# A change to a kernel

A Trainium2 kernel in raw Bass. Each change is traced through the code before it is run; then its result is given, and at the end why.

## The inputs

From the reference program:

~~~python
kernel_name = 'mk_gnn_ffn_d1_gnn_r8_44c12b'
~~~

The reference program's inputs, by name, type and shape:

~~~text
x: float32 [6250, 256]
src: int32 [106250]
dst: int32 [106250]
edge_type_400: int32 [106250]
L0_gnn_rel1: float32 [400, 256]
L0_gnn_W_in1: float32 [256, 256]
L0_gnn_W_out1: float32 [256, 256]
L0_gnn_W_loop1: float32 [256, 256]
L0_gnn_b1: float32 [256]
L0_gnn_rel2: float32 [400, 256]
L0_gnn_W_in2: float32 [256, 256]
L0_gnn_W_out2: float32 [256, 256]
L0_gnn_W_loop2: float32 [256, 256]
L0_gnn_b2: float32 [256]
L0_gnn_res: float32 [1]
L0_gnn_mu_w: float32 [256, 256]
L0_gnn_mu_b: float32 [256]
L0_ffn_Wr: float32 [256, 8]
L0_ffn_br: float32 [8]
L0_ffn_W1: float32 [8, 256, 512]
L0_ffn_b1: float32 [8, 512]
L0_ffn_W2: float32 [8, 512, 256]
L0_ffn_b2: float32 [8, 256]
L0_ffn_gamma: float32 [256]
L0_ffn_beta: float32 [256]
~~~

## The kernel

This version passes the check below. Parts that the changes do not touch are left out, as marked.

~~~python
from contextlib import ExitStack
import concourse.bass as bass
from concourse import mybir
ALU = mybir.AluOpType
ACT = mybir.ActivationFunctionType
F32 = mybir.dt.float32
I32 = mybir.dt.int32
U32 = mybir.dt.uint32
F32R = mybir.dt.float32r
AX_X = mybir.AxisListType.X
ds = bass.ds
P = 128
NODES, DIM = 6250, 256
DC = DIM // P
CHUNK = 2 * P
CHUNKS = -(-NODES // CHUNK)
NODES_PAD = CHUNKS * CHUNK
LAST_PARTS = -(-(NODES - (CHUNKS - 1) * CHUNK) // P)
EDGES = 106250
HALF = EDGES // 2
GROUP = 4
RING = 16
GROUPS_IN_RING = RING // GROUP
TILES_HALF = -(-HALF // (P * RING)) * RING
TILES = 2 * TILES_HALF
GROUPS = TILES // GROUP
STEPS = TILES // RING
WIN = 80
PAIRS = GROUPS // 2
assert PAIRS % 2 == 0 and GROUPS_IN_RING == 4
HOT_ACT = 2
CLEAR_AT = 32
WINDOWS = -(-NODES // WIN)
ACC_W = NODES_PAD
assert NODES - 1 + WIN <= ACC_W
FAR = 16384
RELS = 400
TYPE_ROWS = GROUPS // 2
assert TYPE_ROWS <= P
# ... lines 40 to 46 stand in the diff
TOP = 2
EPS = 1e-5
DEEP = 4
BUFS = 4
CAPACITY = float(-(-NODES * 5 // (4 * EXPERTS)))
def wait_past(eng, sem, value):
    if not isinstance(value, int) or value > 0:
        eng.wait_ge(sem, value)
def wait_apart(eng, sem, value, passed):
    if not isinstance(value, int) or value > 0:
        eng.wait_ge(sem, value)
        eng.sem_inc(passed, 1)
def over_chunks(eng, *stages, ring=2, deep=None):
    unroll = deep or ring
    def turn(c, step, q):
        for lag, stage in stages:
            if not isinstance(c, int) or 0 <= c - lag < CHUNKS:
                place = [(q - lag) % ring, unroll // ring * step + (q - lag) // ring]
                if deep:
                    place += [(q - lag) % deep, step + (q - lag) // deep]
                stage(c - lag, *place)
    last = max(lag for lag, _ in stages)
    apart = 2 if deep else 1 - -last // ring
    for c in range(apart * unroll):
        turn(c, c // unroll, c % unroll)
    with eng.Fori(apart, CHUNKS // unroll) as i:
        for q in range(unroll):
            turn(unroll * i + q, i, q)
    for c in range(CHUNKS // unroll * unroll, CHUNKS + last):
        turn(c, c // unroll, c % unroll)
class Scope:
    def __init__(self, nc, ctx, name):
        self.nc, self.ctx, self.name = nc, ctx, name
# ... lines 80 to 88 left out
    def sem(self, name):
        self.sems.append(self.nc.alloc_semaphore(f"{self.name}_{name}"))
        return self.sems[-1]
# ... lines 92 to 103 left out
def phase_setup(nc, K, x, dst_tiles, src_tiles, res, emb, types):
    with ExitStack() as ctx:
        s = Scope(nc, ctx, "set")
        dst_i = s.sb("dst_i", [P, TILES], I32)
        types_i = s.sb("types_i", [P, 2 * GROUP * P], I32)
# ... lines 109 to 134 left out
        chain = s.sem("chain")
# ... lines 136 to 169 left out
        def _(pool):
            pool.memset(K["ident"][:], 0.0).then_inc(consts, 1)
            pool.memset(K["ones_r"][:].bitcast(F32), 1.0).then_inc(consts, 1)
            pool.iota(K["type_of"][:], [[P, RCHUNKS]], base=0, channel_multiplier=1,
# ... lines 174 to 184 left out
            def inverse_deviation(c, b, n):
                pool.wait_ge(mv_done, 2 * c + 2)
                wait_past(pool, emb_late, c + 1 - BUFS)
                pool.tensor_tensor(rstd[:, b], mv[:, b, :, 1], K["eps"][:], ALU.add).then_inc(rstd_done, 1)
                pool.tensor_tensor(minus_mean[:, b], mv[:, b, 1, 0:1], minus_one[:], ALU.mult).then_inc(turned_round, 1)
# ... lines 190 to 193 left out
                pool.tensor_tensor(minus_mean[:, b], minus_mean[:, b], rstd[:, b, 1:2], ALU.mult).then_inc(centred, 1)
# ... lines 195 to 201 left out
        def _(dve):
            def lowest_and_highest(c, *place):
                if isinstance(c, int) and c == 1:
                    dve.wait_ge(tables, 1)
                    dve.scalar_tensor_tensor(real[:], K["dst"][:], float(FAR), K["dst"][:],
                                             ALU.is_lt, ALU.mult).then_inc(chain, 1)
                    dve.tensor_reduce(reach[:, 0], K["dst"][:].rearrange("p (g t) -> p g t", t=2 * GROUP), AX_X,
                                      ALU.min).then_inc(reached, 1)
                    dve.wait_ge(chain, 1)
                    dve.tensor_reduce(reach[:, 1], real[:].rearrange("p (g t) -> p g t", t=2 * GROUP), AX_X,
                                      ALU.max).then_inc(reached, 1)
            def of_all_rows(c, *place):
                if isinstance(c, int) and c == 5:
                    dve.wait_ge(reach_turned, 1)
                    for h, op in enumerate((ALU.min, ALU.max)):
                        dve.tensor_reduce(ends[0:PAIRS, h:h + 1], turned[0:PAIRS, h], AX_X, op).then_inc(ends_done, 1)
                    for h, sign in enumerate((-1.0, 1.0)):
                        dve.wait_ge(ends_done, h + 1)
                        dve.tensor_scalar(spread[0:PAIRS, h], K["ident"][0:PAIRS, 0:PAIRS], ends[0:PAIRS, h:h + 1], sign,
                                          ALU.mult, ALU.mult).then_inc(spread_done, 1)
            def edge_tables(c, *place):
                if not isinstance(c, int) or c != 3:
                    return
                dve.wait_ge(widened, 1)
                dve.tensor_copy(span[:], gmax).then_inc(chain, 1)
                dve.tensor_tensor(K["dst_rel"][:].rearrange("p (g t) -> p g t", t=2 * GROUP),
                                  K["dst"][:].rearrange("p (g t) -> p g t", t=2 * GROUP),
                                  minus_gmin.unsqueeze(2).to_broadcast([P, PAIRS, 2 * GROUP]), ALU.add).then_inc(chain, 1)
                dve.tensor_tensor(acc_at[:], half_at[:], minus_gmin, ALU.subtract).then_inc(chain, 1)
                dve.tensor_copy(K["half_at"][:], half_at[:]).then_inc(chain, 1)
                dve.wait_ge(chain, 2)
                dve.tensor_tensor(span[:], span[:], minus_gmin, ALU.add).then_inc(chain, 1)
                dve.wait_ge(chain, 4)
                dve.tensor_copy(K["acc_at"][:], acc_at[:]).then_inc(chain, 1)
                dve.wait_ge(chain, 6)
# ... lines 237 to 245 stand in the diff
                dve.wait_ge(x_in[d], 16 * (m + 1))
                for j in range(2):
                    dve.bn_stats(stats[:, b, j], x_rows[:, d, j]).then_inc(stats_done, 1)
                wait_past(dve, emb_late, c + 1 - BUFS)
                for j in range(2):
                    wait_apart(dve, stats_done, 2 * c + 1 + j, passed)
                    dve.bn_aggr(mv[:, b, j], stats[:, b, j]).then_inc(mv_done, 1)
            def normalize(c, b, n, d, m):
                dve.wait_ge(rstd_done, 2 * c + 2)
                wait_past(dve, stored[b], 16 * n)
                wait_past(dve, tr_done, c + 1 - BUFS)
                dve.tensor_scalar(e_rows[:, b, 0], x_rows[:, d, 0], mv[:, b, 0, 0:1],
                                  rstd[:, b, 0:1], ALU.subtract, ALU.mult).then_inc(emb_done, 1)
            dve.wait_ge(consts, 9)
            over_chunks(dve, (0, moments), (1, normalize), (0, lowest_and_highest), (0, of_all_rows), (6, edge_tables),
                        ring=BUFS, deep=2 * BUFS)
        @block.tensor
        def _(pe):
            pe.wait_ge(consts, 9)
            def transpose(c, b, n):
                pe.wait_ge(emb_late, c + 1)
                wait_past(pe, copied, c + 1 - BUFS)
                for k in range(DC):
                    for j in range(2):
                        ins = pe.transpose(tr[b][:, k, j * P:(j + 1) * P],
                                           e_rows[:, b, j, k * P:(k + 1) * P], K["ident"][:])
                ins.then_inc(tr_done, 1)
            def turn_reach(c, *place):
                if isinstance(c, int) and c == 2:
                    pe.wait_ge(reached, 2)
                    for h in range(2):
                        ins = pe.transpose(turned[0:PAIRS, h], reach[:, h], K["ident"][:])
                    ins.then_inc(reach_turned, 1)
# ... lines 279 to 313 left out
            if not isinstance(g, int) or 0 <= g < GROUPS:
                stage(g, (q - lag) % GROUPS_IN_RING, step)
    apart = 2 if rolled else STEPS
    for i in range(apart):
        for q in range(GROUPS_IN_RING):
            turn(i, q)
    if rolled:
        with eng.Fori(apart, STEPS) as i:
            for q in range(GROUPS_IN_RING):
                turn(i, q)
    for t in range(max(lag for lag, _ in stages)):
        turn(STEPS + t // GROUPS_IN_RING, t % GROUPS_IN_RING)
def phase_edges(nc, K, layer, nodes, rel, nodes_t, matrices):
    first = layer == 0
    with ExitStack() as ctx:
        s = Scope(nc, ctx, f"edge{layer}")
        rel_hi = s.sb("rel_hi", [P, RCHUNKS, DIM], F32R)
        rel_lo = s.sb("rel_lo", [P, FULL, DIM], F32R)
        pick = s.sb("pick", [P, P], F32R)
        hot = s.sb("hot", [P, 2, RCHUNKS, GROUP * P], F32R)
        w_raw = K["work"][:].rearrange("p a b f -> p (a b f)")
        xg = [w_raw.rearrange("p (t d) -> p t d", d=DIM), s.sb("xg", [P, RING // 2, DIM])[:]]
        rel_sb = xg[1][:, RING // 2 - RCHUNKS:, :]
        m_hi = s.sb("m_hi", [P, 2, GROUP, DIM + 2], F32R)
        m_lo = s.sb("m_lo", [P, 2, GROUP, DIM], F32R)
        sel = s.sb("sel", [P, GROUPS_IN_RING, GROUP * WIN + P - WIN], F32R)
        sums_sb = s.sb("sums_sb", [WIN, 2, DIM + 2])
        shifted = s.sb("shifted", [P, GROUP])
        win_base = s.sb("win_base", [P, 1])
        rg = [s.ps(f"rg{b}", [P, GROUP, DIM]) for b in range(2)]
        typ = [s.ps(f"typ{b}", [P, GROUP * P]) for b in range(2)]
        small = [s.ps(f"small{b}", [P, 512]) for b in range(2)]
        sums = [v[:, 0:DIM + 2] for v in small]
# ... lines 347 to 353 stand in the diff
        typ_done = s.sem("typ_done")
        gathered = [s.sem(f"gathered{q}") for q in range(GROUPS_IN_RING)]
        hot_done = s.sem("hot_done")
        distances = s.sem("distances")
        hot_act = s.sem("hot_act")
        rel_done = s.sem("rel_done")
        rel_tile = s.sem("rel_tile")
        messages = s.sem("messages")
        hi_done = s.sem("hi_done")
        lo_done = s.sem("lo_done")
        filled = s.sem("filled")
        summed = s.sem("summed")
        sums_copied = s.sem("sums_copied")
        turned = s.sem("turned")
        added = s.sem("added")
        win_step = s.sem("win_step")
        win_selected = s.sem("win_selected")
        win_summed = s.sem("win_summed")
        win_added = s.sem("win_added")
        passed = s.sem("passed")
        matrices_in = s.sem("matrices_in")
        if first:
            columns_out = s.sem("columns_out")
            cleared = s.sem("cleared")
        block = ctx.enter_context(nc.Block())
        @block.sync
# ... lines 380 to 390 stand in the diff
                                 columns(K, chunks).rearrange("p c k n -> p c (k n)")).then_inc(columns_out, 16)
            sp.wait_ge(messages, GROUPS - 2)
            for k, matrix in enumerate(matrices):
                sp.dma_start(w_raw[:, k * DC * DIM:(k + 1) * DC * DIM].rearrange("p (c m) -> p c m", c=DC),
                             matrix.rearrange("(c p) m -> p c m", p=P)).then_inc(matrices_in, 16)
            sp.wait_ge(matrices_in, 16 * len(matrices))
            if first:
                sp.wait_ge(columns_out, 16 * CHUNKS // 5)
        @block.gpsimd
        def _(pool):
            def gather(g, q, i):
                if isinstance(g, int) and g == GROUPS_IN_RING - 1:
                    pool.wait_ge(rel_split, 3)
                for t in range(GROUP):
                    if t < GROUP - 1:
                        wait_past(pool, rel_tile, (GROUP - 1) * (g - 2) + t + 1)
                    else:
                        wait_past(pool, rel_done, g - 1)
                    at = K["src"][:, GROUP * g + t:GROUP * g + t + 1]
                    pool.indirect_dma_start(xg[q // 2][:, GROUP * (q % 2) + t, :], None, nodes,
                                            bass.IndirectOffsetOnAxis(ap=at, axis=0)).then_inc(gathered[q], 16)
            over_groups(pool, (0, gather))
        @block.scalar
        def _(act):
            def high(g, q, i):
                act.wait_ge(messages, g + 1)
                act.copy(m_hi[:, q % 2, :, 0:DIM], rg[q % 2][:]).then_inc(hi_done, 1)
            def distance(g, q, i):
                act.wait_ge(typ_done, g + 1)
                for c in range(HOT_ACT):
                    act.activation(hot[:, q % 2, c], typ[q % 2][:], ACT.Abs,
                                   bias=K["minus_type"][:, c:c + 1]).then_inc(distances, 1)
            def one_hot(g, q, i):
                for c in range(HOT_ACT):
                    act.wait_ge(distances, HOT_ACT * g + c + 1)
                    ins = act.activation(hot[:, q % 2, c], hot[:, q % 2, c].bitcast(F32), ACT.Relu,
                                         bias=1.0, scale=-1.0)
                ins.then_inc(hot_act, 1)
            def copy_sums(g, q, i):
                if q % 2 == 1:
                    act.wait_ge(summed, g // 2 + 1)
                    act.copy(sums_sb[:, q // 2], sums[q // 2][0:WIN, :]).then_inc(sums_copied, 1)
            def clear(c):
                if c == 0:
                    act.wait_ge(columns_out, 16 * CHUNKS // 5)
                act.copy(K["acc"][:, ds(ACC_W + c * CHUNK, CHUNK), :], K["zeros"][:]).then_inc(cleared, 1)
            def clear_one(g, q, i):
                if first and CLEAR_AT <= g < CLEAR_AT + CHUNKS:
                    clear(g - CLEAR_AT)
            def later(stage):
                def run(g, q, i):
                    if not isinstance(g, int) or g > 0:
                        stage(g, q, i)
                return run
            distance(0, 0, 0)
            one_hot(0, 0, 0)
            widest = act.value_load(K["span"][0:1, 0:1], min_val=0, max_val=2 * FAR)
            with act.If(widest >= WIN):
                if first:
                    for c in range(CHUNKS):
                        clear(c)
                over_groups(act, (0, later(distance)), (2, high), (0, later(one_hot)), rolled=True)
            with act.Else():
# ... lines 454 to 460 stand in the diff
                for c in range(HOT_ACT, RCHUNKS):
                    ins = dve.tensor_scalar(hot[:, q % 2, c], typ[q % 2][:], K["type_of"][:, c:c + 1], None,
                                            ALU.is_equal)
                ins.then_inc(hot_done, 1)
            def one_hot_later(g, q, i):
                if not isinstance(g, int) or g > 0:
                    one_hot(g, q, i)
            def message(g, q, i):
                at = slice(GROUP * (q % 2), GROUP * (q % 2 + 1))
                dve.wait_ge(gathered[q], 16 * GROUP * (i + 1))
                dve.wait_ge(rel_done, g + 1)
                dve.tensor_tensor(rg[q % 2][:], xg[q // 2][:, at, :], rg[q % 2][:], ALU.mult).then_inc(messages, 1)
            def low(g, q, i):
                dve.wait_ge(hi_done, g + 1)
                dve.tensor_tensor(m_lo[:, q % 2], rg[q % 2][:], m_hi[:, q % 2, :, 0:DIM].bitcast(F32),
                                  ALU.subtract).then_inc(lo_done, 1)
            def select(out, dst):
                return dve.tensor_tensor(out, K["node_iota"][:].unsqueeze(1).to_broadcast([P, GROUP, WIN]),
                                         dst.unsqueeze(2).to_broadcast([P, GROUP, WIN]), ALU.is_equal)
            def add(b, base, acc_at):
                part = K["acc"][:, ds(acc_at, WIN), :]
                ins = dve.tensor_tensor(part, part, sums_t[b][:, 0:DC, :].rearrange("p k n -> p n k"), ALU.add)
                if first:
                    part = K["deg"][:, ds(base, WIN)]
                    ins = dve.tensor_tensor(part, part, sums_t[b][:, DC, :], ALU.add)
                return ins
            def short():
                def one_window(g, q, i):
                    select(sel_at(q, 0, GROUP * WIN).rearrange("p (t n) -> p t n", n=WIN),
                           K["dst_rel"][:, ds(GROUP * g, GROUP)])
                def add_window(g, q, i):
                    if q % 2 == 0:
                        return
                    p = g // 2
                    half_at = 0 if p < PAIRS // 2 else ACC_W
                    acc_at = dve.value_load(K["acc_at"][0:1, p:p + 1], min_val=half_at, max_val=half_at + ACC_W - WIN)
                    dve.wait_ge(turned, p + 1)
                    wait_past(dve, added, p)
                    if first and p == PAIRS // 2:
                        dve.wait_ge(cleared, CHUNKS)
                    add(q // 2, acc_at - half_at, acc_at).then_inc(added, 1)
                over_groups(dve, (2, message), (2, one_window), (4, add_window), (2, low), (0, one_hot_later))
            def long():
                dve.sem_inc(win_added, 1)
                if first:
                    dve.wait_ge(cleared, CHUNKS)
                def pick_row(g, q, i):
                    if q % 2 == 0:
                        wait_past(dve, typ_done, g)
                        wait_past(dve, picked, 2 * i + q // 2)
                        dve.tensor_copy(pick[0:TYPE_ROWS], K["ident"][0:TYPE_ROWS, ds(2 * i + q // 2, 1)]
                                        .to_broadcast([TYPE_ROWS, P])).then_inc(picked, 1)
                def all_windows(g, q, i):
                    half_at = dve.value_load(K["half_at"][0:1, ds(2 * i + q // 2, 1)], min_val=0, max_val=ACC_W)
                    dve.memset(win_base[:], -float(WIN)).then_inc(win_step, 1)
                    with dve.Fori(0, WINDOWS) as w:
                        dve.wait_ge(win_step, g * (2 * WINDOWS + 1) + 2 * w + 1)
                        dve.tensor_scalar(win_base[:], win_base[:], float(WIN), None, ALU.add).then_inc(win_step, 1)
                        dve.wait_ge(win_step, g * (2 * WINDOWS + 1) + 2 * w + 2)
                        dve.tensor_scalar(shifted[:], K["dst"][:, ds(GROUP * g, GROUP)], win_base[:, 0:1], None,
                                          ALU.subtract).then_inc(win_step, 1)
                        dve.wait_ge(win_step, g * (2 * WINDOWS + 1) + 2 * w + 3)
                        select(sel_at(q, 0, GROUP * WIN).rearrange("p (t n) -> p t n", n=WIN),
                               shifted[:]).then_inc(win_selected, 1)
                        dve.wait_ge(win_summed, g * WINDOWS + w + 1)
                        add(0, w * WIN, half_at + w * WIN).then_inc(win_added, 1)
                over_groups(dve, (0, pick_row), (2, message), (2, low), (0, one_hot_later), (3, all_windows),
# ... lines 528 to 540 stand in the diff
            widest = dve.value_load(K["span"][0:1, 0:1], min_val=0, max_val=2 * FAR)
            with dve.If(widest >= WIN):
                long()
            with dve.Else():
                short()
        @block.tensor
        def _(pe):
            def spread_types(g, q, i):
                if isinstance(g, int):
                    row = K["ident_r"][0:TYPE_ROWS, g // 2:g // 2 + 1].to_broadcast([TYPE_ROWS, P])
                else:
                    pe.wait_ge(picked, 2 * i + q // 2 + 1)
                    row = pick[0:TYPE_ROWS, :]
                pe.matmul(typ[q % 2][:], row, K["typ"][0:TYPE_ROWS, q % 2 * GROUP * P:(q % 2 + 1) * GROUP * P],
                          start=True, stop=True).then_inc(typ_done, 1)
            def spread_later(g, q, i):
                if not isinstance(g, int) or g > 1:
                    spread_types(g, q, i)
            def relation_rows(g, q, i):
                if isinstance(g, int) and g == 0:
                    pe.wait_ge(rel_split, 3)
# ... lines 562 to 575 stand in the diff
                    for t in range(GROUP):
                        lhs = sel_at(q, t, P)
                        pe.matmul(sums[q // 2][:], lhs, m_hi[:, q % 2, t, :], start=(q % 2 == 0 and t == 0), stop=False)
                        ins = pe.matmul(sums[q // 2][:, 0:DIM], lhs, m_lo[:, q % 2, t, :], start=False,
                                        stop=(q % 2 == 1 and t == GROUP - 1))
                    if q % 2 == 1:
                        ins.then_inc(summed, 1)
                def turn_over(g, q, i):
                    if q % 2 == 0:
                        return
                    pe.wait_ge(sums_copied, g // 2 + 1)
                    for k in range(DC):
                        ins = pe.transpose(sums_t[q // 2][:, k, :], sums_sb[:, q // 2, k * P:(k + 1) * P],
                                           K["ident"][0:WIN, 0:WIN])
                    if first:
                        ins = pe.transpose(sums_t[q // 2][:, DC, :],
                                           sums_sb[:, q // 2, DIM:DIM + 1].to_broadcast([WIN, P]),
                                           K["ident"][0:WIN, 0:WIN])
                    ins.then_inc(turned, 1)
                over_groups(pe, (4, one_window), (2, relation_rows), (0, spread_later), (4, turn_over))
            def long():
                def sum_window(q):
                    for k in range(DC):
                        for part in (m_hi, m_lo):
                            for t in range(GROUP):
                                ins = pe.matmul(sums_t[0][:, k, :], part[:, q % 2, t, k * P:(k + 1) * P],
                                                sel_at(q, t, WIN), start=(part is m_hi and t == 0),
                                                stop=(part is m_lo and t == GROUP - 1))
                    if first:
                        for t in range(GROUP):
                            ins = pe.matmul(sums_t[0][:, DC, :], K["ones_r"][:], sel_at(q, t, WIN),
                                            start=(t == 0), stop=(t == GROUP - 1))
                    return ins
# ... lines 609 to 624 left out
def phase_dense(nc, K, layer, prev_t, next_t, next_rows, b, tail=None):
    first = layer == 0
    with ExitStack() as ctx:
# ... lines 628 to 632 left out
        rows = work[:, 1].rearrange("p b (j d) -> p b j d", j=2)
# ... lines 634 to 645 left out
        halves = [slice(k * n_mat * DC * DIM // 2, (k + 1) * n_mat * DC * DIM // 2) for k in range(2)]
# ... lines 647 to 701 left out
        def part(k, c):
            return K["ln_parts"][:, k, ds(c, 1)].rearrange("p o k n -> p (o k) n")
        block = ctx.enter_context(nc.Block())
        def low_part(eng, h, c, b):
            eng.wait_ge(scaled_hi, 2 * c + h + 1)
            wait_past(eng, lin_done, c - 1)
            eng.tensor_tensor(scaled[1][:, b, h], sums(h, c).rearrange("p n k -> p k n"),
                              scaled[0][:, b, h].bitcast(F32), ALU.subtract).then_inc(scaled_lo[h], 1)
        @block.sync
        def _(sp):
# ... lines 712 to 726 left out
            def store_rows(c, b, n, d, m):
                sp.wait_ge(rows_done, c + 1)
                sp.dma_start(rows_of(next_rows, c), rows[:, b]).then_inc(rows_out[b], 16)
            def store_x2(c, b, n, d, m):
# ... lines 731 to 733 left out
                sp.dma_start(rows_of(xl_dram, c, parts(c)), rows[:, b, 0:parts(c)]).then_inc(rows_out[b], 16)
# ... lines 735 to 749 left out
        def _(pool):
            def previous_low(c, b, n, d, m):
                pool.wait_ge(prev_hi, c + 1)
                wait_past(pool, lin_done, c - 1)
                pool.tensor_tensor(prev_parts[1][:, b], prev[:, d], prev_parts[0][:, b].bitcast(F32),
                                   ALU.subtract).then_inc(prev_lo, 1)
# ... lines 756 to 762 left out
            def inverse_deviation(c, b, n, d, m):
                pool.wait_ge(mv_done, 2 * c + parts(c))
                wait_past(pool, rows_done, c - 1)
                at = slice(0, parts(c))
                pool.tensor_tensor(rstd[:, b, at], mv[:, b, at, 1], K["eps"][:, at], ALU.add).then_inc(rstd_done, 1)
                pool.tensor_tensor(minus_mean[:, b, at], mv[:, b, at, 0], minus_one[:, at], ALU.mult)\
# ... lines 769 to 773 left out
                pool.tensor_tensor(minus_mean[:, b, at], minus_mean[:, b, at], rstd[:, b, at], ALU.mult)\
                    .then_inc(centred, 1)
            def add_bias(c, b, n, d, m):
# ... lines 777 to 779 left out
                pool.tensor_tensor(xb[:, d], xb[:, d], mub_sb[:].unsqueeze(1).to_broadcast([P, 2, DIM]),
                                   ALU.add).then_inc(xb_done, 1)
            def h_low(c, b, n, d, m):
                pool.wait_ge(h_hi, c + 1)
                wait_past(pool, mu_done, c - 1)
                at = slice(0, width(c))
                pool.tensor_tensor(h_parts[1][:, b, :, at], h_t[:, b, :, at], h_parts[0][:, b, :, at].bitcast(F32),
                                   ALU.subtract).then_inc(h_lo, 1)
            over_chunks(pool, (0, previous_low), (4, inverse_deviation), (2, h_low), (2, add_bias), deep=DEEP)
        @block.vector
        def _(dve):
            def clamp(a, z):
                at = slice(a * CHUNK, z * CHUNK)
# ... lines 793 to 795 left out
            def scale(c, b, n, d, m):
# ... lines 797 to 801 left out
                for h in range(2):
                    dve.tensor_tensor(sums(h, c), sums(h, c), degrees(c).unsqueeze(2).to_broadcast([P, CHUNK, DC]),
                                      ALU.mult).then_inc(scaled_done, 1)
# ... lines 805 to 810 left out
            def combine(c, b, n, d, m):
                dve.wait_ge(lin_done, c + 1)
                wait_past(dve, h_lo, c - 1)
                at = slice(0, width(c))
                dve.tensor_tensor(h_t[:, b, :, at], lin[b][:, :, at],
                                  degrees(c)[:, at].unsqueeze(1).to_broadcast([P, DC, width(c)]),
                                  ALU.mult).then_inc(normed, 1)
                dve.wait_ge(normed, c + 1)
                dve.tensor_tensor(h_t[:, b, :, at], h_t[:, b, :, at], own[b][:, :, at], ALU.add).then_inc(combined, 1)
            def residual(c, b, n, d, m):
                dve.wait_ge(tanh_done, DC * c + DC)
                at = slice(0, width(c))
                dve.scalar_tensor_tensor(h_t[:, b, :, at], h_t[:, b, :, at], K["res"][:, 0:1], prev[:, d, :, at],
                                         ALU.mult, ALU.add).then_inc(h_done, 1)
            def moments(c, b, n, d, m):
                dve.wait_ge(mu_done, c + 1)
                dve.wait_ge(xb_done, c + 1)
                at = slice(0, parts(c))
                dve.tensor_tensor(x2[:, d, at], xb[:, d, at], mu[b][:, at], ALU.add).then_inc(x2_done, 1)
# ... lines 830 to 836 left out
            def columns_low(c, b, n, d, m):
                dve.wait_ge(cols_hi, c + 1)
                at = slice(0, width(c))
                dve.tensor_tensor(part(1, c)[:, :, at], tr[b][:, :, at], part(0, c)[:, :, at].bitcast(F32),
                                  ALU.subtract).then_inc(cols_lo, 1)
            def weights_low(c, *place):
                if isinstance(c, int) and c == 0:
                    for k, half in enumerate(halves):
                        dve.wait_ge(w_hi, k + 1)
                        dve.tensor_tensor(w[1][:].rearrange("p a c m -> p (a c m)")[:, half], w_raw[:, half],
                                          w[0][:].rearrange("p a c m -> p (a c m)")[:, half].bitcast(F32),
                                          ALU.subtract).then_inc(w_lo, 1)
# ... lines 849 to 854 left out
        def _(pe):
            pe.wait_ge(w_lo, 2)
            def linear(c, b, n, d, m):
# ... lines 858 to 864 left out
                at = slice(0, width(c))
                for o in range(DC):
                    cols = slice(o * P, (o + 1) * P)
# ... lines 868 to 892 left out
            def to_columns(c, b, n, d, m):
                pe.wait_ge(rows_done, c + 1)
                wait_past(pe, cols_lo, c - 1)
                for k in range(DC):
                    for j in range(parts(c)):
                        ins = pe.transpose(tr[b][:, k, j * P:(j + 1) * P], rows[:, b, j, k * P:(k + 1) * P],
# ... lines 899 to 905 left out
        def _(act):
# ... lines 907 to 930 left out
            def h_high(c, b, n, d, m):
                act.wait_ge(h_done, c + 1)
                wait_past(act, mu_done, c - 1)
                at = slice(0, width(c))
                act.copy(h_parts[0][:, b, :, at], h_t[:, b, :, at]).then_inc(h_hi, 1)
            def normalize(c, b, n, d, m):
# ... lines 937 to 939 left out
                for j in range(parts(c)):
                    ins = act.activation(rows[:, b, j], x2[:, d, j], ACT.Identity, bias=minus_mean[:, b, j:j + 1],
# ... lines 942 to 947 left out
            def tanh(c, b, n, d, m):
# ... lines 949 to 956 left out
                at = slice(0, width(c))
# ... lines 958 to 960 left out
            def copy_rows(c, b, n, d, m):
                act.wait_ge(tr_done, c + 1)
                wait_past(act, rows_out[b], 16 * n)
                act.copy(rows[:, b, 0:parts(c)], tr[b][:, 0:parts(c)]).then_inc(rows_done, 1)
            def copy_columns(c, b, n, d, m):
# ... lines 966 to 969 left out
                at = slice(0, width(c))
# ... lines 971 to 973 left out
                act.copy(part(0, c)[:, :, at], tr[b][:, :, at]).then_inc(cols_hi, 1)
# ... lines 975 to 980 left out
def phase_ffn(nc, K, x2_dram, xl_dram, W1, b1, W2, b2, gamma, beta, out):
    with ExitStack() as ctx:
# ... lines 983 to 986 left out
        def carve(*shape, part):
# ... lines 988 to 991 left out
            at = part[:, used:used + size]
# ... lines 993 to 995 left out
        w1 = [carve(TOP, DC, HID, part=area) for _ in range(2)]
        w2 = [carve(TOP, HC, DIM, part=area), K["w2_lo"][:]]
# ... lines 998 to 1000 left out
        w2_raw = carve(TOP, HC, DIM, part=work)
        w1_raw = carve(TOP, DC, HID, part=work)
        used = 0
        y = carve(2, 2, DIM, part=work)
        o = carve(2, 2, DIM, part=work)
        full = carve(2, U // 2, CHUNK, part=work)
# ... lines 1007 to 1017 left out
        one = s.sb("one", [P, 8])
# ... lines 1019 to 1062 left out
        def _(sp):
# ... lines 1064 to 1074 left out
            def load(c, b, n):
                wait_past(sp, o_done, c - 1)
                at = slice(0, parts(c))
# ... lines 1078 to 1086 left out
        def _(pool):
            pool.wait_ge(small_in, 32)
            pool.wait_ge(weighted, 4)
            def add_bias(c, b, n):
                pool.wait_ge(rows_in[b], 32 * (n + 1))
                at = slice(0, parts(c))
                for v, k in ((xl, 2), (x2, 1)):
                    pool.tensor_tensor(v[:, b, at], v[:, b, at], affine[:, k].unsqueeze(1).to_broadcast([P, parts(c), DIM]),
                                       ALU.add).then_inc(biased, 1)
            def inverse_deviation(c, b, n):
                at = slice(0, parts(c))
                pool.wait_ge(mv_done, 2 * c + parts(c))
                wait_past(pool, z_done, 2 * c - 2)
                pool.tensor_tensor(rstd[:, b, at], mv[:, b, at, 1], K["eps"][:, at], ALU.add).then_inc(rstd_done, 1)
# ... lines 1101 to 1104 left out
        def _(dve):
# ... lines 1106 to 1111 left out
            link(dve.tensor_reduce(mean[:], K["node_sums"][:], AX_X, ALU.add))
            dve.tensor_copy(mean_b, mean[:].unsqueeze(2).to_broadcast([P, DC, P])).then_inc(mean_ready, 1)
            dve.wait_ge(logits_done, 1)
            link(dve.scalar_tensor_tensor(lg[:], route[:, 0:EXPERTS], 1.0 / NODES, K["br"][:], ALU.mult, ALU.add))
            def softmax(turn):
                link(dve.tensor_reduce(one[:, 0:1], lg[:], AX_X, ALU.max))
                dve.tensor_scalar(lg[:], lg[:], one[:, 0:1], None, ALU.subtract).then_inc(shifted, 1)
                dve.wait_ge(exp_done, turn)
                link(dve.tensor_reduce(one[:, 1:2], ex[:], AX_X, ALU.add))
                link(dve.reciprocal(one[:, 2:3], one[:, 1:2]))
                link(dve.tensor_scalar(rw[:], ex[:], one[:, 2:3], None, ALU.mult))
            softmax(1)
            link(dve.tensor_scalar(cap[:], rw[:], float(NODES), CAPACITY, ALU.mult, ALU.max))
            link(dve.reciprocal(cap[:], cap[:]))
            link(dve.scalar_tensor_tensor(lg[:], cap[:], CAPACITY, rw[:], ALU.mult, ALU.mult))
# ... lines 1127 to 1129 left out
            dve.tensor_tensor(lg[:, 0:1], top[:, 1:2], top[:, 0:1], ALU.subtract).then_inc(shifted, 1)
            dve.wait_ge(exp_done, 3)
            link(dve.tensor_scalar(one[:, 3:4], ex[:, 0:1], 1.0, None, ALU.add))
            link(dve.reciprocal(w_top[:, 0:1], one[:, 3:4]))
            link(dve.tensor_tensor(w_top[:, 1:2], ex[:, 0:1], w_top[:, 0:1], ALU.mult))
            for k in range(TOP):
                for half in range(2):
                    dve.wait_ge(w1_hi, 2 * k + half + 1)
                    at = slice(half * HID // 2, (half + 1) * HID // 2)
                    dve.tensor_tensor(w1[1][:, k, :, at], w1_raw[:, k, :, at], w1[0][:, k, :, at].bitcast(F32),
                                      ALU.subtract).then_inc(w1_lo, 1)
            dve.wait_ge(experts_in, 64)
            for k in range(TOP):
                dve.tensor_scalar(w2_raw[:, k], w2_raw[:, k], w_top[:, k:k + 1], None, ALU.mult).then_inc(weighted, 1)
            dve.tensor_scalar(affine[:, 2], b2_sb[:, 0], w_top[:, 0:1], None, ALU.mult).then_inc(weighted, 1)
            dve.wait_ge(weighted, 3)
            dve.scalar_tensor_tensor(affine[:, 2], b2_sb[:, 1], w_top[:, 1:2], affine[:, 2], ALU.mult,
                                     ALU.add).then_inc(weighted, 1)
            def w2_low(c, *place):
                if isinstance(c, int) and c == 0:
                    dve.wait_ge(w2_split, 1)
                    dve.tensor_tensor(w2[1], w2_raw, w2[0].bitcast(F32), ALU.subtract).then_inc(w2_split, 1)
            def low(half):
                def stage(c, b, n):
                    dve.wait_ge(hid_hi, 2 * c + half + 1)
                    at = slice(half * U // 2, (half + 1) * U // 2)
                    to = slice(0, width(c))
                    dve.tensor_tensor(hid[1][:, b, at, to], full[:, half, :, to], hid[0][:, b, at, to].bitcast(F32),
                                      ALU.subtract).then_inc(hid_lo, 1)
                return stage
            def moments(c, b, n):
                dve.wait_ge(down_done, c + 1)
                dve.wait_ge(biased, 2 * c + 2)
                at = slice(0, parts(c))
                dve.tensor_tensor(y[:, b, at], down[b][:, at], xl[:, b, at], ALU.add).then_inc(y_done, 1)
# ... lines 1165 to 1170 left out
            def finish(c, b, n):
                dve.wait_ge(rstd_done, 2 * c + 2)
                at = slice(0, parts(c))
                for j in range(parts(c)):
                    dve.tensor_scalar(y[:, b, j], y[:, b, j], mv[:, b, j, 0:1], rstd[:, b, j:j + 1],
                                      ALU.subtract, ALU.mult).then_inc(z_done, 1)
                dve.wait_ge(z_done, 2 * c + parts(c))
                dve.tensor_tensor(y[:, b, at], y[:, b, at], affine[:, 0].unsqueeze(1).to_broadcast([P, parts(c), DIM]),
                                  ALU.mult).then_inc(g_done, 1)
                dve.wait_ge(g_done, c + 1)
                wait_past(dve, stored[b], 16 * n)
                dve.tensor_tensor(o[:, b, at], y[:, b, at], x2[:, b, at], ALU.add).then_inc(o_done, 1)
            over_chunks(dve, (2, moments), (0, low(0)), (2, finish), (0, low(1)), (0, w2_low))
        @block.tensor
        def _(pe):
# ... lines 1186 to 1189 left out
            def widen(c, b, n):
                for u in range(U):
# ... lines 1192 to 1194 left out
                    for k in range(DC):
                        ins = product(pe, up[u % 4][:, 0:width(c)],
                                      [w[:, u // HC, k, (u % HC) * P:(u % HC + 1) * P] for w in w1],
                                      [K["ln_parts"][:, part, ds(c, 1), k, 0:width(c)].rearrange("p o n -> p (o n)")
                                       for part in range(2)],
# ... lines 1200 to 1214 left out
        def _(act):
# ... lines 1216 to 1221 left out
            for k in range(TOP):
                act.wait_ge(w1_in[k], 16)
                for half in range(2):
                    at = slice(half * HID // 2, (half + 1) * HID // 2)
# ... lines 1226 to 1240 left out
                                       bias=b1_sb[:, u // HC, u % HC:u % HC + 1]).then_inc(gelu_done, 1)
                return stage
            def high(half):
                def stage(c, b, n):
                    act.wait_ge(gelu_done, U * c + (half + 1) * U // 2)
                    wait_past(act, down_done, c - 1)
                    to = slice(0, width(c))
                    act.copy(hid[0][:, b, half * U // 2:(half + 1) * U // 2, to], full[:, half, :, to]).then_inc(hid_hi, 1)
                return stage
            over_chunks(act, (0, gelu(0)), (0, high(0)), (0, gelu(1)), (0, high(1)), (0, w2_high))
def build(nc, a, out):
    emb = nc.dram_tensor("emb", [NODES_PAD, DIM], F32, kind="Internal").ap()
    emb_t = nc.dram_tensor("emb_t", [CHUNKS, P, DC * CHUNK], F32, kind="Internal").ap()
    h = nc.dram_tensor("h", [NODES_PAD, DIM], F32, kind="Internal").ap()
    h_t = nc.dram_tensor("h_t", [CHUNKS, P, DC * CHUNK], F32, kind="Internal").ap()
    x2 = nc.dram_tensor("x2", [NODES_PAD, DIM], F32, kind="Internal").ap()
    xl = nc.dram_tensor("xl", [NODES_PAD, DIM], F32, kind="Internal").ap()
    with ExitStack() as ctx:
        K = {}
        def keep(name, shape, dt=F32):
            K[name] = ctx.enter_context(nc.sbuf_tensor(name, shape, dt))
        for name, shape, alias, alias_shape in (("acc", [P, 2 * ACC_W, DC], "ln_parts", [P, 2, CHUNKS, DC, CHUNK]),
                                                ("deg", [P, ACC_W], "in_deg", [P, ACC_W])):
            at = -(-nc.sbuf_base // 32) * 32
            keep(name, shape)
            K[alias] = nc.alloc_sbuf_tensor_at(alias, alias_shape, F32R, offset=at)
            assert nc.sbuf_base == at + 4 * shape[1] * (shape[2] if len(shape) == 3 else 1)
        at = -(-nc.sbuf_base // 32) * 32
        keep("work", [P, 2, 2, DC * CHUNK])
        K["w2_lo"] = nc.alloc_sbuf_tensor_at("w2_lo", [P, TOP, HC, DIM], F32R, offset=at)
        assert nc.sbuf_base == at + 4 * 4 * DC * CHUNK and TOP * HC * DIM == 4 * DC * CHUNK
        keep("ident", [P, P])
        keep("ones_r", [P, P], F32R)
# ... lines 1274 to 1279 stand in the diff
        keep("node_iota", [P, WIN])
        keep("res", [P, 1])
        keep("node_sums", [P, DC, CHUNKS])
        with ExitStack() as edge_tables:
            for name, shape, dt in (("dst", [P, TILES], F32), ("dst_rel", [P, TILES], F32),
                                    ("acc_at", [P, PAIRS], I32),
                                    ("half_at", [P, PAIRS], I32), ("span", [P, 1], I32),
                                    ("src", [P, TILES], I32), ("typ", [P, 2 * GROUP * P], F32R)):
                K[name] = edge_tables.enter_context(nc.sbuf_tensor(name, shape, dt))
            phase_setup(nc, K, a["x"], a["dst"], a["src"], a["L0_gnn_res"], emb, a["edge_type_400"])
            phase_edges(nc, K, 0, emb, a["L0_gnn_rel1"], emb_t,
                        (a["L0_gnn_W_in1"], a["L0_gnn_W_out1"], a["L0_gnn_W_loop1"]))
            phase_dense(nc, K, 0, emb_t, h_t, h, a["L0_gnn_b1"])
            phase_edges(nc, K, 1, h, a["L0_gnn_rel2"], None,
                        (a["L0_gnn_W_in2"], a["L0_gnn_W_out2"], a["L0_gnn_W_loop2"], a["L0_gnn_mu_w"]))
        keep("wr", [P, DC, EXPERTS])
        keep("br", [P, EXPERTS])
        phase_dense(nc, K, 1, h_t, None, None, a["L0_gnn_b2"],
                    (a["x"], a["L0_gnn_mu_b"], x2, xl, a["L0_ffn_Wr"], a["L0_ffn_br"]))
        phase_ffn(nc, K, x2, xl, *(a["L0_ffn_" + n] for n in ("W1", "b1", "W2", "b2", "gamma", "beta")),
                  out)
def kernel(**inputs):
    import numpy as np
    from concourse import bacc
    from concourse.bass_utils import run_bass_kernel_spmd
    arrays = {n: np.ascontiguousarray(v) for n, v in inputs.items()}
    def by_tiles(v, fill):
        out = np.full((2, TILES_HALF * P), fill, v.dtype)
        out[:, :HALF] = v.reshape(2, HALF)
        return out.reshape(TILES, P)
    x = np.zeros((NODES_PAD, DIM), arrays["x"].dtype)
    x[:NODES] = arrays["x"]
    arrays["x"] = x
# ... lines 1313 to 1324 left out
~~~

## The check

Each version is built for the chip and then run in the instruction-level simulator with its race detector on. The run must end, and the outputs must be finite and agree with the reference within bounds. A version can fail by a data race, a semaphore race, a deadlock, NaN or inf, wrong values, a read of memory that it has not written, or a refusal by the build. The simulator fills memory that was never written with NaN and refuses most reads of bytes that still belong to an earlier tile. The race detector takes semaphore waits and drains, with what follows from them, as order. Queue order serves between TensorE's matmuls and transposes, except in the row-tile case below; on another engine it does not order a compute instruction's write after an earlier compute instruction's read, whatever the distance. It also counts as data races, when nothing orders them, two engines on one PSUM bank and 32-partition quadrant, reads included; two matmuls from different row tiles of one tiling mode into one bank and quadrant; and two Pool instructions in which different Q7 cores both read or both write the same 16 partitions, the cores being counted from each operand's start partition. A wait on an engine's compute instruction covers its earlier compute instructions. Most reads of SBUF or PSUM bytes last written under another tensor's name are refused, padding included.

## Change 1, to the kernel above

~~~diff
--- before.py
+++ after.py
@@ -40,7 +40,9 @@
 FULL = RELS // P
 REST = RELS - FULL * P
 RCHUNKS = FULL + 1
-assert 0 < REST and 2 * REST <= P
+ROWS = P // GROUP
+assert 2 * REST == ROWS == 32
+TILE_ORDER = (0, 2, 1, 3)
 HID = 512
 HC = HID // P
 EXPERTS = 8
@@ -237,9 +239,17 @@
                 dve.tensor_reduce(span_max[:], span[:], AX_X, ALU.max).then_inc(chain, 1)
                 dve.wait_ge(chain, 8)
                 dve.tensor_copy(K["span"][:], span_max[:]).then_inc(chain, 1)
-                dve.tensor_scalar(K["type_of"][32:64, FULL:], K["type_of"][32:64, FULL:], -32.0, None,
-                                  ALU.add).then_inc(chain, 1)
-                dve.wait_ge(chain, 10)
+                for t in range(1, GROUP):
+                    at = slice(t * ROWS, (t + 1) * ROWS)
+                    dve.tensor_scalar(K["type_of"][at, FULL:], K["type_of"][at, FULL:], -float(t * ROWS), None,
+                                      ALU.add).then_inc(chain, 1)
+                dve.wait_ge(chain, 8 + GROUP)
+                dve.tensor_scalar(K["minus_low"][:], K["type_of"][:, FULL:], float(RELS), -1.0, ALU.is_ge,
+                                  ALU.mult).then_inc(chain, 1)
+                dve.wait_ge(chain, 9 + GROUP)
+                dve.scalar_tensor_tensor(K["type_of"][:, FULL:], K["minus_low"][:], float(REST), K["type_of"][:, FULL:],
+                                         ALU.mult, ALU.add).then_inc(chain, 1)
+                dve.wait_ge(chain, 10 + GROUP)
                 dve.tensor_scalar(K["minus_type"][:], K["type_of"][:], -1.0, None, ALU.mult).then_inc(chain, 1)
                 dve.tensor_copy(K["ident_r"][:], K["ident"][:]).then_inc(chain, 1)
             def moments(c, b, n, d, m):
@@ -347,7 +357,6 @@
         sums_t = [v[:, 512 - (DC + 1) * WIN:].rearrange("p (k n) -> p k n", n=WIN) for v in small]
         def sel_at(q, t, width):
             return sel[:, q, t * WIN:t * WIN + width]
-        rel_zero = s.sem("rel_zero")
         rel_in = s.sem("rel_in")
         rel_split = s.sem("rel_split")
         picked = s.sem("picked")
@@ -380,11 +389,10 @@
         def _(sp):
             sp.dma_start(rel_sb[:, 0:FULL, :], rel[0:FULL * P, :].rearrange("(c p) d -> p c d", p=P))\
               .then_inc(rel_in, 16)
-            sp.wait_ge(rel_zero, 1)
-            for at in (0, 32):
+            for at in range(0, P, REST):
                 sp.dma_start(rel_sb[at:at + REST, FULL, :], rel[FULL * P:RELS, :]).then_inc(rel_in, 16)
             if first:
-                sp.wait_ge(rel_in, 48)
+                sp.wait_ge(rel_in, 16 * (1 + P // REST))
                 for at in range(0, CHUNKS, 5):
                     chunks = slice(at, at + 5)
                     sp.dma_start(nodes_t[chunks].rearrange("c p f -> p c f"),
@@ -454,7 +462,6 @@
                 over_groups(act, (0, later(distance)), (2, high), (0, later(one_hot)), (3, copy_sums), (0, clear_one))
         @block.vector
         def _(dve):
-            dve.memset(rel_sb[:, FULL, :], 0.0).then_inc(rel_zero, 1)
             dve.memset(sel[:].bitcast(F32), 0.0).then_inc(filled, 1)
             def one_hot(g, q, i):
                 dve.wait_ge(distances, HOT_ACT * (g + 1))
@@ -528,13 +535,13 @@
                             rolled=True)
                 dve.wait_ge(win_added, GROUPS * WINDOWS + 1)
             one_hot(0, 0, 0)
-            dve.wait_ge(rel_in, 48)
+            dve.wait_ge(rel_in, 16 * (1 + P // REST))
             dve.tensor_copy(rel_hi[:], rel_sb).then_inc(rel_split, 1)
             dve.wait_ge(rel_split, 1)
             dve.tensor_tensor(rel_lo[:], rel_sb[:, 0:FULL, :], rel_hi[:, 0:FULL, :].bitcast(F32),
                               ALU.subtract).then_inc(rel_split, 1)
-            dve.tensor_tensor(rel_hi[32:32 + REST, FULL, :], rel_sb[32:32 + REST, FULL, :],
-                              rel_hi[32:32 + REST, FULL, :].bitcast(F32), ALU.subtract).then_inc(rel_split, 1)
+            dve.scalar_tensor_tensor(rel_hi[:, FULL, :], rel_hi[:, FULL, :].bitcast(F32), K["minus_low"][:],
+                                     rel_sb[:, FULL, :], ALU.mult, ALU.add).then_inc(rel_split, 1)
             dve.memset(m_hi[:, :, :, DIM:].bitcast(F32), 0.0).then_inc(filled, 1)
             dve.wait_ge(filled, 2)
             dve.memset(m_hi[:, :, :, DIM:DIM + 1].bitcast(F32), 1.0).then_inc(filled, 1)
@@ -562,14 +569,19 @@
                     pe.wait_ge(filled, 3)
                 pe.wait_ge(hot_done, g + 1)
                 pe.wait_ge(hot_act, g + 1)
-                for t in range(GROUP):
-                    for c in range(RCHUNKS):
-                        for part in (rel_hi, rel_lo) if c < FULL else (rel_hi,):
-                            ins = pe.matmul(rg[q % 2][:, t, :], hot[:, q % 2, c, t * P:(t + 1) * P], part[:, c, :],
-                                            start=(c == 0 and part is rel_hi), stop=(c == FULL))
-                    if t < GROUP - 1:
-                        ins.then_inc(rel_tile, 1)
-                ins.then_inc(rel_done, 1)
+                for both in (TILE_ORDER[0:2], TILE_ORDER[2:4]):
+                    for t in both:
+                        for c in range(FULL):
+                            for part in (rel_hi, rel_lo):
+                                ins = pe.matmul(rg[q % 2][:, t, :], hot[:, q % 2, c, t * P:(t + 1) * P], part[:, c, :],
+                                                start=(c == 0 and part is rel_hi), stop=False)
+                        if t == both[0]:
+                            ins.then_inc(rel_tile, 1)
+                    for t in both:
+                        rows = slice(t * ROWS, (t + 1) * ROWS)
+                        ins = pe.matmul(rg[q % 2][:, t, :], hot[rows, q % 2, FULL, t * P:(t + 1) * P],
+                                        rel_hi[rows, FULL, :], start=False, stop=True)
+                    ins.then_inc(*((rel_tile, 1) if t != TILE_ORDER[-1] else (rel_done, 1)))
             def short():
                 def one_window(g, q, i):
                     pe.wait_ge(lo_done, g + 1)
@@ -1274,6 +1286,7 @@
         keep("ident_r", [P, P], F32R)
         keep("type_of", [P, RCHUNKS])
         keep("minus_type", [P, RCHUNKS])
+        keep("minus_low", [P, 1])
         keep("minus_half", [P, 2])
         keep("eps", [P, 2])
         keep("zeros", [P, CHUNK, DC])
~~~

### Trace

1. Hunks in order.
 - Constants: `ROWS` = 128//4 = 32, the assert `2 * REST == ROWS == 32`, and `TILE_ORDER`.
 - Setup: `type_of` column 3 is remapped, a new `minus_low` is written, and the `chain` counts move.
 - Edges: semaphore `rel_zero` is dropped.
 - Sync: eight 16-row loads replace two, and the `rel_in` target changes.
 - Vector: the zeroing memset of `rel_sb[:, FULL, :]` goes, the `rel_in` wait changes, and the low part is formed by `scalar_tensor_tensor`.
 - TensorE: `relation_rows` takes tiles in order 0,2 then 1,3, with a 32-row last product. `rel_tile` and `rel_done` are placed anew.
 - Build: `keep("minus_low", [P, 1])`.

2. Constants. RELS = 400, so FULL = 3, REST = 400-384 = 16 and RCHUNKS = 4. The assert gives 32 == 32 == 32 and holds.

3. `chain` values. `lowest_and_highest` gives 1. In `edge_tables`: span copy 2, dst_rel 3, acc_at 4, half_at 5, span add 6, acc_at copy 7, max 8, span 9. The three quadrant adds give 10, 11, 12, and the wait is 8+4 = 12. `minus_low` gives 13 and is waited at 9+4 = 13. The fused update gives 14 and is waited at 14 before `minus_type`. Every read-after-write on the Vector queue is thus behind a semaphore. Whether another engine waits on `chain` lies in omitted lines; larger totals would still meet a wait for a smaller count.

4. Values in `type_of[:, 3]`. By the old offset of -32, the iota is taken as 384+p. Rows 32t..32t+31 become 384+(p mod 32). `is_ge` 400, times -1, gives -1 where p mod 32 ≥ 16, else -0. Adding 16 times that yields 384+(p mod 16). Row 5 gives 389, row 21 gives 389, row 127 gives 399. Each 32-row block names every remaining relation twice, once high and once low. `minus_type` is read only for columns 0 and 1, which do not change. The slices start at 32, 64, 96 with 32 partitions each, one tensor input apiece. The fused update has both inputs at partition 0, so no input pair starts in different quadrants.

5. Could `rel_sb` now hold NaN rows, with the memset gone? `range(0, 128, 16)` makes starts 0,16,...,112, each of 16 rows, so all 128 partitions of the chunk are written. The memset's only sync companion was `rel_zero`, which ordered the loads after it. Both are removed together, and `filled` still counts sel 1, m_hi 2, ones 3. The loads are disjoint by partition. The first load never waited on `rel_zero`, and the scope's buffer is entered in a fresh block.

6. `rel_in` total. One load plus 128//16 = 8 loads give nine increments of 16, or 144. Both waits are 16*(1+8) = 144, the full total, so no partial mix of completions can meet them.

7. Low part. `rel_hi` = rounded `rel_sb`, waited by `rel_split` 1. Then `rel_hi*minus_low + rel_sb`: low rows give raw minus high, stored as F32R. High rows give raw plus a signed zero, rounded to F32R again, which equals the high value. Out and in0 are the same addresses element by element. The preceding `rel_lo` subtraction reads only chunks 0..2, disjoint from the chunk written. `rel_split` reaches 3, which PE and the gather of group 3 (overwriting `xg[1]` tiles 4..7) both await. `minus_low` is written in setup under that name on all 128 partitions.

8. Does the 32-row product give the right sum? `hot[rows, q % 2, FULL, ...]` for tile t selects the high row and the low row of the type, so the result is hi+lo. A type below 384 matches neither. A type of 400 or more now matches no row and adds nothing. `hot` column 3 is written by Vector on all partitions. Both operands start at the same partition 0/32/64/96, each a legal row-tile position, with output on 128 partitions and 256 columns.

9. PSUM banks. `rg` is 4*256*4 = 4096 bytes, two banks: t=0,1 in the first, t=2,3 in the second. The order is full 0 (start, bank A), full 2 (start, bank B), row tile 0 (A), row tile 2 (B), full 1 (A), full 3 (B), row tile 1 (A), row tile 3 (B). Could the start of tile 1 clear bits tile 0 still needs? The Trainium skill's PSUM page says a start clears bits over the whole bank, not data. Tile 0's last product is already issued, so its sum stays. No two groups are open together in a bank.

10. Could different row tiles meet in one bank? Adjacent 0 and 2 use A and B, and adjacent 1 and 3 use A and B. Between row tile 0 and row tile 1 in A stand six full-height products into A that use all array rows. The same holds for 2 and 3 in B. Natural order 0,1 would have collided; `TILE_ORDER` avoids it. The next group goes to the other `rg`, starting with full products. Full height against 32 rows is another tiling mode, where the order of the queue serves. `spread_types` contracts 104 rows and `turn_over` 80, neither a small row tile.

11. Semaphores in `relation_rows`. `rel_tile` rises at full 0, at row tile 2 and at full 1, three per group. `rel_done` rises once at row tile 3. Group g ends at 3(g+1), matching the gather's `(GROUP - 1) * (g - 2) + t + 1`. For g=4 the waits are 7, 8, 9 and `rel_done` 3, all from group 2. Group 2's products follow `one_window(0)`, which waits `lo_done` 1, hence message(0) has read its slot. In the middle, g=100 waits from 295, at group 98, after `lo_done` 97, so slot 96 is free. The last, g=207, waits 616..618, from group 205. The earlier position of the first increment does not pass the waits that open the group.

12. Does `rel_done` cover tile 1's last product, in another row tile? The Trainium skill's TensorE page states that matmuls complete in program order even across tiles, so Vector's whole-`rg` read in `message` is ordered. `hot` reuse follows `typ_done`, from a matmul issued after the row tiles.

13. Space in the edge phase: kept 140512, tables 14944, phase 56736, total 212192 bytes against 208 KiB = 212992. The 32 bytes of `minus_low` fit with 800 left, if that figure is the builder's exact limit. The other phases' buffers are partly omitted.

14. Weighing. Counts, values and initialisation all close. The riskiest access is the row-tile accumulation into a bank shared by two tiles; `for both in (TILE_ORDER[0:2], TILE_ORDER[2:4])` closes it, with full-height products between. Residual doubt is the treatment of mixed tiling modes and the narrow space. The version is expected to pass.

Verdict before the run: it passes the check (chance of passing: 83 in 100).

### Result

The version failed with a data race.

~~~text
PsumBankConflict: PSUM bank conflict (core 0): PE WRITE(edge0_rg0) and the earlier PE WRITE(edge0_rg0) both use PSUM bank 0, partitions 0-31, and nothing orders them: the earlier instruction is PE instruction #119 and engine PE is only synchronized with PE instructions through #105. PSUM collision: two Tensor Engine matmuls from different row tiles (stationary operands at SBUF partitions 0 and 32, tiling mode 32x128) write the same PSUM bank quadrant (partitions 0-127 and 0-127) without ordering. The PE array runs different row tiles of one tiling mode concurrently; on trn2 this is NRT error 1004 (PSUM_COLLISION) at 4 or more fp32 columns per matmul and silently wrong sums at 1-2 columns.
Prior Instruction I-12787 :  PE Matmult out=[dt.float32@edge0_rg0_set:[[1024, 128], [1, 256]]] in=[dt.float32r@edge0_rel_hi_set+768:[[1024, 32], [1, 256]], dt.float32r@edge0_hot_set+1536:[[4096, 32], [1, 128]]] start_tensor_calc=False stop_tensor_calc=True tile_size=(32, 128) tile_position=(0, 0) 
Current Instruction I-12801 :  PE Matmult out=[dt.float32@edge0_rg0_set+256:[[1024, 128], [1, 256]]] in=[dt.float32r@edge0_rel_hi_set+33536:[[1024, 32], [1, 256]], dt.float32r@edge0_hot_set+132736:[[4096, 32], [1, 128]]] start_tensor_calc=False stop_tensor_calc=True tile_size=(32, 128) tile_position=(32, 0) 
~~~

## Trying a fix

The message pairs two last products of group 0 in `edge0_rg0`. I-12787, PE #119, is tile 0's, at tile position (0, 0). I-12801 is tile 1's: output offset 256, `rel_hi` offset 33536 = 32*1024 + 768, position (32, 0). Both write bank 0. The 14 numbers between them are row tile 2, six full products each for tiles 1 and 3, then row tile 1. Step 10 took those full products as order, but queue order does not serve between row tiles of one tiling mode in one bank and quadrant, and PE is synchronized only through #105. The 32-row `pe.matmul` over `hot[rows, q % 2, FULL, ...]` set this off; tiles 2 and 3 in the other bank have the same fault. PE must wait for the first pair before the second pair's row tiles. One wait on `rel_tile` there serves both banks.

~~~diff
--- before.py
+++ after.py
@@ -578,4 +578,6 @@
                         if t == both[0]:
                             ins.then_inc(rel_tile, 1)
+                    if both[0] == TILE_ORDER[2]:
+                        pe.wait_ge(rel_tile, (GROUP - 1) * (g + 1))
                     for t in both:
                         rows = slice(t * ROWS, (t + 1) * ROWS)
~~~

Before row tile 1, `rel_tile` has 3g + 3 increments queued, the last on full tile 1, so the wait can be met, and it covers row tiles 0 and 2. Later `rel_tile` increments follow the wait, so the gather's counts stand. Reuse of `rg` two groups on is ordered through `lo_done` in the short branch, and likely in the long one. No space is added. The risk left is a second fault behind this one, such as the rounding of the low part. Chance of passing: 88 in 100.

The patched version passed the check.

The run confirms that the added wait closes the conflict; the patched version was not run on a chip. It cures the fault, with slightly more order than needed: `rel_tile` at 3g + 2 covers row tile 2, while 3g + 3 also waits for full tile 1. "PE must wait" is too strong, since one row tile per bank would also do. Of "The 14 numbers between them", 13 lie between; the last is I-12801. The long branch's reuse of `rg` was guessed from left-out lines.

## Why change 1 failed

The deciding rule stands in the check's text and in the message: queue order does not serve between row tiles of one tiling mode that write one bank and quadrant, and for the check the full-height products in between add no order here. Before the change, every last product contracted all 128 partitions, so no bank saw two row tiles.

The Trainium skill's PSUM page makes overlapping row tiles in one bank a real collision, raised or silently wrong. Whether twelve full products leave any overlap on a chip is not shown here.

The trace in hindsight. Step 10 went wrong. It found the exact pair, then dismissed it: "Between row tile 0 and row tile 1 in A stand six full-height products into A that use all array rows." The check states "Queue order serves between TensorE's matmuls and transposes, except in the row-tile case below", with no exception for distance or for products between. Listing the waits between the two products in `relation_rows` would have shown none: both lie in one group, after its last `pe.wait_ge`. The patched version puts one there.

Step 10's "`TILE_ORDER` avoids it" is false too, since that order only keeps adjacent row-tile products in different banks. Step 14 repeated the error by naming the `for both` line as the closing one. The increment counts in step 11 (295, and 616 to 618) hold.

To carry over. When a change splits a contraction into row tiles, list for each PSUM bank and 32-partition quadrant every row tile of that mode that writes it, and require one row tile there, or between two of them a semaphore wait or drain that covers the earlier product; issue distance and full-height matmuls in between do not count as order for the check.
